# Attention pipeline schedule: value products two slots behind the scores, new order of work within a slot, and the dependent slot tables moved one later

A Trainium2 kernel in raw Bass, reviewed for correctness before it was run.

## The reference

~~~python
import numpy as np
import jax
import jax.numpy as jnp
def _softmax(x, axis=-1):
    return jax.nn.softmax(x, axis=axis)
def _gelu(x):
    return jax.nn.gelu(x, approximate=True)
def _silu(x):
    return jax.nn.silu(x)
def _sigmoid(x):
    return jax.nn.sigmoid(x)
def _layernorm(x, axis=-1, eps=1e-05):
    m = jnp.mean(x, axis=axis, keepdims=True)
    v = jnp.var(x, axis=axis, keepdims=True)
    return (x - m) / jnp.sqrt(v + eps)
def _scatter_add(tgt, idx, src, axis=0):
    return tgt.at[idx].add(src)
def _segment_sum(src, seg, n):
    return jax.ops.segment_sum(src, seg, n)
kernel_name = 'mk_sandwich_d1_jaxref_r4_d11921'
def setup_inputs(seed: int=0):
    np.random.seed(seed)
    _w = jnp.asarray
    def _L0_attn_setup():
        import jax, jax.numpy as jnp
        import numpy as np
        B, N, D, H = (2, 512, 256, 16)
        HD = D // H
        SCALING = (D / H) ** 0.5
        EPS = 1e-05
        key = jax.random.key(seed)
        k1, k2, k3 = jax.random.split(key, 3)
        return {'z': jax.random.normal(k1, (B, N, D), dtype=jnp.float32), 'ln_scale': jnp.ones((D,), dtype=jnp.float32), 'ln_bias': jnp.zeros((D,), dtype=jnp.float32), 'w_qkv': jax.random.normal(k2, (D, 3 * D), dtype=jnp.float32) * D ** (-0.5), 'w_proj': jax.random.normal(k3, (D, D), dtype=jnp.float32) * D ** (-0.5), 'b_proj': jnp.zeros((D,), dtype=jnp.float32)}
    _L0_attn_in = _L0_attn_setup()
    def _L0_ffn_setup():
        import jax, jax.numpy as jnp
        import numpy as np
        EPS = 1e-05
        def _ln(x, g, b):
            mu = jnp.mean(x, axis=-1, keepdims=True)
            var = jnp.mean(jnp.square(x - mu), axis=-1, keepdims=True)
            return (x - mu) * jax.lax.rsqrt(var + EPS) * g + b
        def _forward(x, index_b, index_t, sw1, sb1, sw2, sb2, sw3, sb3, s_ln_g, s_ln_b, sg_w, sg_b, eg_w, eg_b, exp_bias, ew1, eb1, ew2, eb2, ew3, eb3, sel_ln_g, sel_ln_b):
            x1 = jnp.einsum('btd,hd->bth', x, sw1) + sb1
            x2 = jnp.einsum('btd,hd->bth', x, sw2) + sb2
            sh = _ln(jax.nn.silu(x1) * x2, s_ln_g, s_ln_b)
            shared_out = jnp.einsum('bth,dh->btd', sh, sw3) + sb3
            x_moe = x[index_b, index_t]
            shared_scores = jax.nn.sigmoid(x_moe @ sg_w.T + sg_b)
            expert_scores = jax.nn.sigmoid(x_moe @ eg_w.T + eg_b)
            top1_idx = jnp.argmax(expert_scores + exp_bias, axis=-1)
            top1_score = jnp.take_along_axis(expert_scores, top1_idx[:, None], axis=-1)
            weights = jax.nn.softmax(jnp.concatenate([shared_scores, top1_score], axis=-1), axis=-1)
            shared_w, expert_w = (weights[:, 0], weights[:, 1])
            shared_moe_out = shared_out[index_b, index_t] * shared_w[:, None]
            h1 = jnp.einsum('md,ehd->meh', x_moe, ew1) + eb1
            h2 = jnp.einsum('md,ehd->meh', x_moe, ew2) + eb2
            z = _ln(jax.nn.silu(h1) * h2, sel_ln_g, sel_ln_b)
            out_all = jnp.einsum('meh,edh->med', z, ew3) + eb3
            expert_out = jnp.take_along_axis(out_all, top1_idx[:, None, None], axis=1)[:, 0]
            expert_moe_out = expert_out * expert_w[:, None]
            final_out = shared_out.at[index_b, index_t].set(shared_moe_out + expert_moe_out)
            return final_out
        B, T, D, E, H, M = (2, 512, 256, 8, 128, 512)
        key = jax.random.key(seed)
        ks = jax.random.split(key, 24)
        s = 0.02
        inp = {}
        inp['x'] = jax.random.normal(ks[0], (B, T, D), jnp.float32)
        flat = jnp.arange(M, dtype=jnp.int32) * 2
        inp['index_b'] = flat // T
        inp['index_t'] = flat % T
        inp['sw1'] = jax.random.normal(ks[1], (H, D), jnp.float32) * s
        inp['sb1'] = jnp.zeros((H,), jnp.float32)
        inp['sw2'] = jax.random.normal(ks[2], (H, D), jnp.float32) * s
        inp['sb2'] = jnp.zeros((H,), jnp.float32)
        inp['sw3'] = jax.random.normal(ks[3], (D, H), jnp.float32) * s
        inp['sb3'] = jnp.zeros((D,), jnp.float32)
        inp['s_ln_g'] = jnp.ones((H,), jnp.float32)
        inp['s_ln_b'] = jnp.zeros((H,), jnp.float32)
        inp['sg_w'] = jax.random.normal(ks[4], (1, D), jnp.float32) * s
        inp['sg_b'] = jnp.zeros((1,), jnp.float32)
        inp['eg_w'] = jax.random.normal(ks[5], (E, D), jnp.float32) * s
        inp['eg_b'] = jnp.zeros((E,), jnp.float32)
        inp['exp_bias'] = jnp.zeros((E,), jnp.float32)
        inp['ew1'] = jax.random.normal(ks[6], (E, H, D), jnp.float32) * s
        inp['eb1'] = jnp.zeros((E, H), jnp.float32)
        inp['ew2'] = jax.random.normal(ks[7], (E, H, D), jnp.float32) * s
        inp['eb2'] = jnp.zeros((E, H), jnp.float32)
        inp['ew3'] = jax.random.normal(ks[8], (E, D, H), jnp.float32) * s
        inp['eb3'] = jnp.zeros((E, D), jnp.float32)
        inp['sel_ln_g'] = jnp.ones((H,), jnp.float32)
        inp['sel_ln_b'] = jnp.zeros((H,), jnp.float32)
        return inp
    _L0_ffn_in = _L0_ffn_setup()
    _d = {'L0_attn_z': _L0_attn_in['z'], 'L0_attn_ln_scale': _L0_attn_in['ln_scale'], 'L0_attn_ln_bias': _L0_attn_in['ln_bias'], 'L0_attn_w_qkv': _L0_attn_in['w_qkv'], 'L0_attn_w_proj': _L0_attn_in['w_proj'], 'L0_attn_b_proj': _L0_attn_in['b_proj'], 'L0_ffn_index_b': _L0_ffn_in['index_b'], 'L0_ffn_index_t': _L0_ffn_in['index_t'], 'L0_ffn_sw1': _L0_ffn_in['sw1'], 'L0_ffn_sb1': _L0_ffn_in['sb1'], 'L0_ffn_sw2': _L0_ffn_in['sw2'], 'L0_ffn_sb2': _L0_ffn_in['sb2'], 'L0_ffn_sw3': _L0_ffn_in['sw3'], 'L0_ffn_sb3': _L0_ffn_in['sb3'], 'L0_ffn_s_ln_g': _L0_ffn_in['s_ln_g'], 'L0_ffn_s_ln_b': _L0_ffn_in['s_ln_b'], 'L0_ffn_sg_w': _L0_ffn_in['sg_w'], 'L0_ffn_sg_b': _L0_ffn_in['sg_b'], 'L0_ffn_eg_w': _L0_ffn_in['eg_w'], 'L0_ffn_eg_b': _L0_ffn_in['eg_b'], 'L0_ffn_exp_bias': _L0_ffn_in['exp_bias'], 'L0_ffn_ew1': _L0_ffn_in['ew1'], 'L0_ffn_eb1': _L0_ffn_in['eb1'], 'L0_ffn_ew2': _L0_ffn_in['ew2'], 'L0_ffn_eb2': _L0_ffn_in['eb2'], 'L0_ffn_ew3': _L0_ffn_in['ew3'], 'L0_ffn_eb3': _L0_ffn_in['eb3'], 'L0_ffn_sel_ln_g': _L0_ffn_in['sel_ln_g'], 'L0_ffn_sel_ln_b': _L0_ffn_in['sel_ln_b']}
    _x0 = _d['L0_attn_z']
    _d['L0_attn_z'] = jax.random.normal(jax.random.fold_in(jax.random.key(seed), 1), (4, 1024, 256), dtype=_x0.dtype)
    del _x0
    return _d
def reference(L0_attn_z, L0_attn_ln_scale, L0_attn_ln_bias, L0_attn_w_qkv, L0_attn_w_proj, L0_attn_b_proj, L0_ffn_index_b, L0_ffn_index_t, L0_ffn_sw1, L0_ffn_sb1, L0_ffn_sw2, L0_ffn_sb2, L0_ffn_sw3, L0_ffn_sb3, L0_ffn_s_ln_g, L0_ffn_s_ln_b, L0_ffn_sg_w, L0_ffn_sg_b, L0_ffn_eg_w, L0_ffn_eg_b, L0_ffn_exp_bias, L0_ffn_ew1, L0_ffn_eb1, L0_ffn_ew2, L0_ffn_eb2, L0_ffn_ew3, L0_ffn_eb3, L0_ffn_sel_ln_g, L0_ffn_sel_ln_b):
    def _L0_attn_ref(z, ln_scale, ln_bias, w_qkv, w_proj, b_proj):
        import jax, jax.numpy as jnp
        import numpy as np
        B, N, D, H = (2, 512, 256, 16)
        HD = D // H
        SCALING = (D / H) ** 0.5
        EPS = 1e-05
        b, n, d = z.shape
        mu = jnp.mean(z, axis=-1, keepdims=True)
        var = jnp.mean(jnp.square(z - mu), axis=-1, keepdims=True)
        zn = (z - mu) / jnp.sqrt(var + EPS) * ln_scale + ln_bias
        qkv = zn @ w_qkv
        qkv5 = qkv.reshape(b, n, H, HD, 3)
        q = jnp.transpose(qkv5[..., 0], (0, 2, 1, 3))
        k = jnp.transpose(qkv5[..., 1], (0, 2, 1, 3))
        v = jnp.transpose(qkv5[..., 2], (0, 2, 1, 3))
        scores = jnp.einsum('bhqd,bhkd->bhqk', q, k) / SCALING
        att = jax.nn.softmax(scores, axis=-1)
        out = jnp.einsum('bhal,bhlv->bhav', att, v)
        out = jnp.transpose(out, (0, 2, 1, 3)).reshape(b, n, d)
        out = out @ w_proj + b_proj
        return z + out
    def _L0_ffn_ref(x, index_b, index_t, sw1, sb1, sw2, sb2, sw3, sb3, s_ln_g, s_ln_b, sg_w, sg_b, eg_w, eg_b, exp_bias, ew1, eb1, ew2, eb2, ew3, eb3, sel_ln_g, sel_ln_b):
        import jax, jax.numpy as jnp
        import numpy as np
        EPS = 1e-05
        def _ln(x, g, b):
            mu = jnp.mean(x, axis=-1, keepdims=True)
            var = jnp.mean(jnp.square(x - mu), axis=-1, keepdims=True)
            return (x - mu) * jax.lax.rsqrt(var + EPS) * g + b
        def _forward(x, index_b, index_t, sw1, sb1, sw2, sb2, sw3, sb3, s_ln_g, s_ln_b, sg_w, sg_b, eg_w, eg_b, exp_bias, ew1, eb1, ew2, eb2, ew3, eb3, sel_ln_g, sel_ln_b):
            x1 = jnp.einsum('btd,hd->bth', x, sw1) + sb1
            x2 = jnp.einsum('btd,hd->bth', x, sw2) + sb2
            sh = _ln(jax.nn.silu(x1) * x2, s_ln_g, s_ln_b)
            shared_out = jnp.einsum('bth,dh->btd', sh, sw3) + sb3
            x_moe = x[index_b, index_t]
            shared_scores = jax.nn.sigmoid(x_moe @ sg_w.T + sg_b)
            expert_scores = jax.nn.sigmoid(x_moe @ eg_w.T + eg_b)
            top1_idx = jnp.argmax(expert_scores + exp_bias, axis=-1)
            top1_score = jnp.take_along_axis(expert_scores, top1_idx[:, None], axis=-1)
            weights = jax.nn.softmax(jnp.concatenate([shared_scores, top1_score], axis=-1), axis=-1)
            shared_w, expert_w = (weights[:, 0], weights[:, 1])
            shared_moe_out = shared_out[index_b, index_t] * shared_w[:, None]
            h1 = jnp.einsum('md,ehd->meh', x_moe, ew1) + eb1
            h2 = jnp.einsum('md,ehd->meh', x_moe, ew2) + eb2
            z = _ln(jax.nn.silu(h1) * h2, sel_ln_g, sel_ln_b)
            out_all = jnp.einsum('meh,edh->med', z, ew3) + eb3
            expert_out = jnp.take_along_axis(out_all, top1_idx[:, None, None], axis=1)[:, 0]
            expert_moe_out = expert_out * expert_w[:, None]
            final_out = shared_out.at[index_b, index_t].set(shared_moe_out + expert_moe_out)
            return final_out
        return _forward(x, index_b, index_t, sw1, sb1, sw2, sb2, sw3, sb3, s_ln_g, s_ln_b, sg_w, sg_b, eg_w, eg_b, exp_bias, ew1, eb1, ew2, eb2, ew3, eb3, sel_ln_g, sel_ln_b)
    x = L0_attn_z
    x = x + _layernorm(_L0_attn_ref(_layernorm(x, axis=-1), L0_attn_ln_scale, L0_attn_ln_bias, L0_attn_w_qkv, L0_attn_w_proj, L0_attn_b_proj), axis=-1)
    x = x + _layernorm(_L0_ffn_ref(_layernorm(x, axis=-1), L0_ffn_index_b, L0_ffn_index_t, L0_ffn_sw1, L0_ffn_sb1, L0_ffn_sw2, L0_ffn_sb2, L0_ffn_sw3, L0_ffn_sb3, L0_ffn_s_ln_g, L0_ffn_s_ln_b, L0_ffn_sg_w, L0_ffn_sg_b, L0_ffn_eg_w, L0_ffn_eg_b, L0_ffn_exp_bias, L0_ffn_ew1, L0_ffn_eb1, L0_ffn_ew2, L0_ffn_eb2, L0_ffn_ew3, L0_ffn_eb3, L0_ffn_sel_ln_g, L0_ffn_sel_ln_b), axis=-1)
    return x
_drawn_inputs = setup_inputs
def setup_inputs(seed=0):
    import zlib
    import numpy as np
    out = dict(_drawn_inputs(seed))
    spreads = {'L0_attn_ln_scale': (1.0, 0.6),
     'L0_attn_ln_bias': (0.0, 0.1),
     'L0_attn_b_proj': (0.0, 0.1),
     'L0_ffn_sb1': (0.0, 0.1),
     'L0_ffn_sb2': (0.0, 0.1),
     'L0_ffn_sb3': (0.0, 0.1),
     'L0_ffn_s_ln_g': (1.0, 0.2),
     'L0_ffn_s_ln_b': (0.0, 0.1),
     'L0_ffn_eg_b': (0.0, 0.1),
     'L0_ffn_exp_bias': (0.0, 0.1),
     'L0_ffn_eb1': (0.0, 0.1),
     'L0_ffn_eb2': (0.0, 0.1),
     'L0_ffn_eb3': (0.0, 0.1),
     'L0_ffn_sel_ln_g': (1.0, 0.6),
     'L0_ffn_sel_ln_b': (0.0, 0.759)}
    factors = {'L0_ffn_sg_w': 8.0}
    for name, (base, spread) in spreads.items():
        noise = np.random.default_rng([zlib.crc32(name.encode()), seed]).standard_normal(out[name].shape)
        drawn = base * np.exp(spread * noise) if base else spread * noise
        out[name] = jnp.asarray(drawn.astype(out[name].dtype))
    for name, factor in factors.items():
        out[name] = (out[name] * factor).astype(out[name].dtype)
    return out
~~~

## The kernel before

This version passed the check below.

Parts that the change does not touch are left out, as marked.

~~~python
import struct
from contextlib import ExitStack
import concourse.bass as bass
from concourse import mybir
P = 128
B, N, D = 4, 1024, 256
H, HD = 16, 16
E, F = 8, 128
M = 512
NT = N // P
KD = D // P
EPS = 1e-5
GH = 4
G = H // GH
HALF = 512
NH = N // HALF
HU = G * NH
QT = HALF // P
KR = 3 * HD
KS = HD - 2
KM = KR + KS + 2
VS = HD + 1
VW = 32
MT = M // P
PRODUCTS = [(0, 0), (1, 0), (0, 1), (1, 1)]
STACK = [(par, HD if r < 3 else KS, 64 * par + r * HD, k, q) for r, (k, q) in enumerate(PRODUCTS) for par in range(2)]
TOP = 2.0 ** 13
MAX_ROW = 2.0 ** 15
ONES = struct.unpack("<f", struct.pack("<HH", 0x3F80, 0x3F80))[0]
SL = HU * NT
NS = B * SL
LEAD = 12
SLOTS = NS + LEAD + 3
QK_LEAD = (4, 5, 6, 7)
QK_AT = (2, 2, 4, 4)
Z_AT = ((18, 18, 20, 20), (9, 9, 17, 17))
V_AT = (25, 25, 49, 49)
P_AT = (19, 19, 21, 21)
QK_NEXT_AT = (33, 33, 35, 35)
X_AT = (41, 41, 42, 42)
H_AT = (44, 44, 47, 47)
U_AT = (57, 57)
W_AT = (59, 59, 61, 61)
MT_AT = (2, 9, 17, 25, 33, 41, 49, 57)
Z_STATS = ((9, 10), (2, 2))
Y_STATS = (21, 21, 25, 25)
X_STATS = (33, 35)
F_AT = ((4, 4), (0, 1))
D_AT = (43, 51, 14, 19)
ROWS = 16 * (1 + GH)
def ring_order():
    at = {-1: [("z", 0, i) for i in (0, 2, 1, 3)] + [("qk", 0, c, h) for c in range(2) for h in range(NH)]
          + [("v", 0, i) for i in range(4)]}
    for t in range(SLOTS):
        w, tau = divmod(t, SL)
        e = t - LEAD
        fill = []
        def add(ok, at, *keys):
            fill.extend(key for key, slot in zip(keys, at) if ok and slot == tau)
        add(1 <= w < B, QK_AT, *(("qk", w, c, h) for c in (2, 3) for h in range(NH)))
        add(w + 1 < B, Z_AT[w > 0], *(("z", w + 1, i) for i in range(4)))
        add(1 <= w < B, P_AT, *(("p", w - 1, i) for i in range(4)))
        add(w + 1 < B, V_AT, *(("v", w + 1, i) for i in range(4)))
        add(w + 1 < B, QK_NEXT_AT, *(("qk", w + 1, c, h) for c in range(2) for h in range(NH)))
        add(1 <= w < B, X_AT, *(("x", w - 1, i) for i in range(4)))
        add(1 <= w < B, H_AT, *(("h", w - 1, i) for i in range(4)))
        add(1 <= w < B, U_AT, *(("u", w - 1, i) for i in range(2)))
        add(1 <= w < B, W_AT, *(("w", w - 1, i) for i in range(4)))
        mt = [("mt", t // 8 - 1)] if tau in MT_AT and 0 <= t // 8 - 1 < B * HU else []
        pairs = [[("max", t, j) for j in js] if t < NS else [] for js in ((0, 1), (2, 3))]
        at[t] = mt + fill + pairs[0] + pairs[1] if e >= 0 else pairs[0] + mt + fill + pairs[1]
    last = B - 1
    at[SLOTS] = ([("p", last, i) for i in range(4)]
                 + [("x", last, 0), ("x", last, 2), ("h", last, 0), ("h", last, 1), ("x", last, 1), ("x", last, 3)]
                 + [("h", last, 2), ("h", last, 3), ("gate",), ("mh", 0), ("mh", 1), ("oh",), ("te", 0), ("tg",)]
                 + [("mw", i) for i in range(2)] + [("u", last, i) for i in range(2)] + [("te", 1)]
                 + [("w", last, i) for i in range(4)])
    return at
RING_AT = ring_order()
RING = [item for t in range(-1, SLOTS + 1) for item in RING_AT[t]]
R_INDEX = {item: i for i, item in enumerate(RING)}
BY_ACT = ("z", "qk", "v", "x", "u", "te", "tg")
ADDED = ("p", "h", "w")
def by_act(key):
    return key[0] in BY_ACT or key[0] in ADDED and key[1] < B - 1
TAKEN = {}
for _item in RING:
    _who = by_act(_item)
    TAKEN[_item] = (_who, sum(1 for k in TAKEN if TAKEN[k][0] == _who))
X_LOADS = [("pre", 0), ("pre", 1), ("pre", 2), ("post", 0), ("pre", 3), ("post", 1), ("post", 2), ("post", 3)]
def slots_of(tau, at):
    return [i for i, slot in enumerate(at) if slot == tau]
def max_item(t, j):
    p = (t % 8) * 2 + j // 2
# ... lines 95 to 98 left out
def build(nc, x, ln_params, w_q, w_k, w_v, w_proj, b_proj, index_b, index_t, sw12, sb12, sw3, sb3,
          hidden_ln, gate_w, gate_b, exp_bias, ew12, ebias12, ew3, eb3, out):
    f32, bf16, f16, i32, u32 = mybir.dt.float32, mybir.dt.bfloat16, mybir.dt.float16, mybir.dt.int32, mybir.dt.uint32
    ALU, ACT, AX = mybir.AluOpType, mybir.ActivationFunctionType, mybir.AxisListType
    x1_dram = nc.dram_tensor("x1_scratch", [B * N, D], f32, kind="Internal").ap()
    over_dram = nc.dram_tensor("reciprocal_scratch", [B * HU, GH * HALF], f32, kind="Internal").ap()
# ... lines 105 to 108 left out
    with ExitStack() as ctx:
        def sb(name, shape, dt=f32):
            return ctx.enter_context(nc.sbuf_tensor(name, shape, dt))
        def sem(name):
            return ctx.enter_context(nc.semaphore(name))
# ... lines 114 to 130 left out
        prob = sb("prob", [P, 2, GH, HALF])
        oT = sb("oT", [P, 2, HALF])
        wq = sb("wq", [P, KD, D])
        wk = sb("wk", [P, KD, D])
# ... lines 135 to 158 left out
        LN = ["z", "y", "x", "u", "f", "m", "g", "e", "o"]
        mv = {k: sb("mv_" + k, [P, NT, 2]) for k in LN}
        lv = {k: sb("lv_" + k, [P, NT]) for k in LN}
        neg = {k: sb("neg_" + k, [P, B if k == "z" else 1, NT]) for k in LN[:5]}
        rstd = {k: sb("rstd_" + k, [P, B if k == "z" else 1, NT]) for k in LN}
        lv2, rstd2, rr, vn, r12 = (sb(n, [P, NT]) for n in ("lv2", "rstd2", "rr", "vn", "r12"))
        idx_in = sb("idx_in", [P, 2, MT], i32)
# ... lines 166 to 199 left out
        sbuf2 = [ctx.enter_context(nc.psum_tensor(f"sc{i}", [P, 2 * HALF], f32)) for i in range(2)]
        ring = [ctx.enter_context(nc.psum_tensor(f"ring{i}", [P, HALF], f32)) for i in range(3)]
        obank = ctx.enter_context(nc.psum_tensor("obank", [P, HALF], f32))
# ... lines 203 to 313 left out
        C_FIRST = 16 * len(first_loads)
        C_ALL = 16 * len(const_loads)
        PACK = [16 * len(STACK), 16 * len(STACK) * NH]
        LARGEST = [item for item in STACK if item[1] == HD]
        REST = [item for item in STACK if item[1] < HD]
        K0 = Q0 = 16 * len(LARGEST)
        def packed(a, k):
            return PACK[a] * k - (Q0 if a == 1 else K0)
        def x_count(kind, b):
            return 16 * (X_LOADS.index((kind, b)) + 1)
        @block.sync
        def _(sp):
            def load_x(b):
                sp.dma_start(x_sb[:, :, :], x_tiles[b, :, :, :]).then_inc(s_xin, 16)
            def pack_step(b, c, i):
                for n in range(2 * i, 2 * i + 2):
                    if n in (0, len(STACK)):
                        sp.wait_ge(s_second, 2 * KD * b + c + (n > 0) + 1)
                        if b > 0:
                            sp.wait_ge(s_av, SL * (b - 1) + (SL // 2 if c < 2 else SL))
                    par, dims, row, k, q = STACK[n if n < len(STACK) else (n - len(STACK)) // NH]
                    rows, h0, src = slice(row, row + dims), c // 2 * 4, slice(par * 64, par * 64 + dims * 4)
                    if n < len(STACK):
                        sp.dma_start(kp[rows, h0:h0 + 4, :], parts[src, 0, k, :]).then_inc(s_pack[0], 16)
                    else:
                        qh = n % NH
                        sp.dma_start(qp[rows, qh, h0:h0 + 4, :],
                                     parts[src, 1, q, qh * HALF:(qh + 1) * HALF]).then_inc(s_pack[1], 16)
            def result_rows(u):
                b, g, qh = u // HU, u % HU // NH, u % NH
                row, cols = GH * HD * (g % 2), slice(qh * HALF, (qh + 1) * HALF)
                sp.wait_ge(s_oT, u + 1)
                if u >= NH:
                    sp.wait_ge(s_recip, u - 1)
                sp.dma_start(total[:, qh, :], oT[HD:P:VW, qh, :]).then_inc(s_total[qh], 16)
                if u % HU == 0 and b > 0:
                    sp.wait_ge(r_full, R_INDEX["p", b - 1, 3] + 1)
                for i in range(GH):
                    sp.dma_start(yA[row + i * HD:row + (i + 1) * HD, g // 2, cols],
                                 oT[i * VW:i * VW + HD, qh, :]).then_inc(s_rows[qh], 16)
            def reciprocals_out(u):
                sp.wait_ge(s_recip, u + 1)
                sp.dma_start(over_dram[u, :].rearrange("(p n) -> p n", p=P), over[:, u % NH, :]).then_inc(s_over[u % NH], 16)
            def reciprocals_in(u):
                b, g, qh = u // HU, u % HU // NH, u % NH
                n = 4 * b + 2 * (g // 2) + qh
                row = GH * HD * (g % 2)
# ... lines 361 to 363 left out
                sp.dma_start(sums[row:row + GH * HD, qh, :],
                             over_dram[u, :].rearrange("(i o n) -> i o n", i=GH, o=1).to_broadcast([GH, HD, HALF]))\
                  .then_inc(s_rows[qh], 16)
            sp.dma_start(x_sb[:, 0:4, :], x_tiles[0, :, 0:4, :]).then_inc(s_xhalf, 16)
            sp.dma_start(x_sb[:, 4:8, :], x_tiles[0, :, 4:8, :]).then_inc(s_xin, 16)
# ... lines 369 to 403 left out
                  .then_inc(s_pack[1], 16)
            sp.wait_ge(s_fixed, 64)
            sp.wait_ge(s_norm["z"], 1)
            load_x(1)
            for t in range(SLOTS):
                w, tau = divmod(t, SL)
                if tau in MT_AT and 0 <= t // 8 - 1 < B * HU:
                    u = t // 8 - 1
                    g, qh = u % HU // NH, u % NH
                    sp.wait_ge(rv_free, TAKEN["mt", u][1] + 1)
                    first = g * GH // 2
                    for par in range(2):
                        for j in range(2):
                            row = 64 * par + KM - 2 + j
                            sp.dma_start(qp[row:row + 1, qh, first:first + 2, :],
                                         mp[GH // 2 * QT * par:GH // 2 * QT * (par + 1), u % 2, j, :])\
                              .then_inc(s_mrow[u % 2], 16)
                for u in range(B * HU):
                    first = 8 * u + 8 + LEAD + (4 if u % HU == 0 else 1)
                    if t == first and u < B * HU - 1:
                        result_rows(u)
                    if t == first + 3 and u < B * HU - 1:
                        reciprocals_out(u)
                    if t == first + 4 and u < B * HU - 1:
                        reciprocals_in(u)
                if w < B and 12 <= tau < 24:
                    pack_step(w, 2, tau - 12)
                if w + 1 < B and 46 <= tau < 58:
                    pack_step(w + 1, 0, tau - 46)
                if 1 <= w < B and tau == 11:
                    if w + 1 < B:
                        sp.wait_ge(s_norm["z"], w + 2)
                    else:
                        sp.wait_ge(s_x1, w - 1)
                    load_x(w - 1)
                if 1 <= w < B and tau == 32:
                    sp.wait_ge(s_x1, w)
# ... lines 441 to 459 left out
            last = B - 1
            sp.wait_ge(s_av, NS)
            sp.dma_start(we12, ew12.rearrange("(k p) e f -> p k e f", p=P)).then_inc(s_we, 16)
            sp.dma_start(we3, ew3).then_inc(s_we, 16)
# ... lines 464 to 472 left out
        def _(pool):
# ... lines 474 to 476 left out
            pool.wait_ge(s_iota, 1)
            nc.gpsimd.affine_select(out=ident[:, :], in_=ident[:, :], compare_op=ALU.not_equal, fill=1.0,
                                    base=0, pattern=[[-1, P]], channel_multiplier=1).then_inc(s_made, 1)
            nc.gpsimd.memset(vaug[:, :, :, :], 0.0).then_inc(s_small, 1)
# ... lines 481 to 540 left out
            def add(kind, b, i):
# ... lines 542 to 545 left out
                if kind == "p":
                    nc.gpsimd.tensor_tensor(x1[:, t, :], x1[:, t, :], zn[:, t, :], ALU.add).then_inc(s_added[kind], 1)
                else:
                    nc.gpsimd.tensor_tensor(hid[:, t, :], hid[:, t, :], {"h": b12, "w": b3}[kind][:, :]
                                            .rearrange("p (o d) -> p o d", o=1).to_broadcast([P, 2, D]),
                                            ALU.add).then_inc(s_added[kind], 1)
            def over_sums(b, kk, qh):
                u = HU * b + (2 * kk + 1) * NH + qh
                cols = slice(qh * HALF, (qh + 1) * HALF)
                pool.wait_ge(s_rows[qh], ROWS * (u // NH + 1))
                nc.gpsimd.tensor_tensor(yA[:, kk, cols], yA[:, kk, cols], sums[:, qh, :], ALU.mult).then_inc(s_div, 1)
            def second_part(b, c):
# ... lines 558 to 577 left out
            for t in range(SLOTS):
                w, tau = divmod(t, SL)
                if tau == (4 if w == 0 else 3) and w < B:
                    second_part(w, 2)
                if tau == (11 if w == 0 else 4) and w + 1 < B:
                    z_chain(w + 1)
                if tau == (6 if w == 0 else 5) and w < B:
                    second_part(w, 3)
                if w == B - 1 and tau == 5:
                    pool.wait_ge(r_full, R_INDEX["qk", B - 1, 3, 1] + 1)
                    nc.gpsimd.memset(wx, 0.0).then_inc(s_wxz, 1)
                if 2 <= w <= B and tau == (6 if w < B else F_AT[1][1]):
                    mean_of("f", w - 2, 0, D)
                    rstd_of("f", w - 2, 0, NT, 0)
# ... lines 592 to 597 left out
                if tau in D_AT:
                    kk, qh = divmod(D_AT.index(tau), NH)
                    if 0 <= w - kk and w - kk < B and (w, qh) != (B, 1):
                        over_sums(w - kk, kk, qh)
# ... lines 602 to 634 left out
            step(nc.gpsimd.memset(pick, 0.0))
            nc.gpsimd.affine_select(out=pick, in_=pick, compare_op=ALU.not_equal, fill=1.0, base=0,
                                    pattern=[[-1, E], [0, P]], channel_multiplier=1).then_inc(s_wide, 1)
            pool.wait_ge(s_pickb, 1)
# ... lines 639 to 669 left out
        def _(sc):
# ... lines 671 to 678 left out
            def ring_item(key):
# ... lines 680 to 687 left out
                elif kind == "qk":
# ... lines 689 to 692 left out
                    if n >= 2 and b == 0:
                        sc.wait_ge(s_lead, i + 1)
                        src, taken, count = sbuf2[i // 2][:, i % 2 * HALF:(i % 2 + 1) * HALF], s_leadfree, i + 1
                    else:
                        src, taken, count = take_r(*key), ra_free, TAKEN[key][1] + 1
                    if h == 0 and n == 0:
# ... lines 699 to 708 left out
                    sc.wait_ge(taken, count)
                    nc.scalar.activation(parts[:, c % 2, 0, half], qkf[:, half], ACT.Copy).then_inc(s_part, 1)
                elif kind == "v":
                    i = key[2]
                    src = take_r(*key)
                    if i == 0 and b >= 2:
                        sc.wait_ge(s_av, SL * (b - 1))
                    if i == 0 and b == 0:
                        sc.wait_ge(s_vset, 1)
                    nc.scalar.activation(
                        vaug[:, b % 2, 2 * i:2 * i + 2, 0:VS * H].rearrange("p t (h c) -> p t h c", c=VS)[:, :, :, 0:HD],
                        src[:, :].rearrange("p (t h d) -> p t h d", t=2, h=H), ACT.Copy).then_inc(ra_free, 1)
                elif kind == "x":
                    evac_T(yT, key, key[2])
                elif kind == "u":
                    evac_T(yT, key, key[2], hln[:, 0:1], hln[:, 1:2])
                elif kind in ADDED:
# ... lines 726 to 730 left out
                    elif kind == "w" and key[2] == 0:
                        sc.wait_ge(s_hc, 4 * b + 4)
                    dst = zn if kind == "p" else hid
                    nc.scalar.activation(dst[:, 2 * key[2]:2 * key[2] + 2, :].rearrange("p t d -> p (t d)"), src[:, :],
                                         ACT.Copy).then_inc(ra_free, 1)
            def tanh(n, t0, T):
                nc.scalar.activation(act[:, t0:t0 + T, :], hid[:, t0:t0 + T, 0:F], ACT.Tanh, scale=0.5)\
# ... lines 738 to 746 left out
            for key in RING_AT[-1]:
                if key[0] != "v":
                    ring_item(key)
            for part in range(2):
                if part == 0:
                    sc.wait_ge(s_part, 4)
                else:
                    sc.wait_ge(s_second, 2)
                for par, dims, row, k, q in LARGEST:
                    if par == 0 and q == part:
                        nc.scalar.dma_start(qp[row:row + dims, 0, 0:4, :],
                                            parts[par * 64:par * 64 + dims * 4, 1, q, 0:HALF]).then_inc(s_q0, 16)
                for i in range(2 * part, 2 * part + 2):
                    ring_item(("v", 0, i))
            sc.wait_ge(s_const, C_ALL)
            for t in range(SLOTS):
                w, tau = divmod(t, SL)
                e = t - LEAD
                for key in RING_AT[t]:
                    if by_act(key):
                        ring_item(key)
                if t in QK_LEAD:
                    i = QK_LEAD.index(t)
                    ring_item(("qk", 0, 2 + i // NH, i % NH))
                for a in range(2):
                    if 0 <= e < NS:
                        if e == 0 and a == 0:
                            sc.wait_ge(s_power, 4)
                        if e >= 2 and a == 0:
                            sc.wait_ge(s_av, e - 1)
                        sc.wait_ge(s_full, 2 * e + a + 1)
                        nc.scalar.activation(prob[:, e % 2, 2 * a:2 * a + 2, :].rearrange("p g n -> p (g n)"),
                                             sbuf2[a][:, :], ACT.Exp, scale=unscale[:, 0:1]).then_inc(s_free, 1)
                if e % 8 == 0 and 0 < e <= NS:
                    u = e // 8 - 1
                    sc.wait_ge(s_av, 8 * u + 8)
                    if u >= NH:
                        sc.wait_ge(s_rows[u % NH], ROWS * (u // NH))
                    nc.scalar.activation(oT[:, u % 2, :], obank[:, :], ACT.Copy).then_inc(s_oT, 1)
                if 1 <= w < B and tau in (46, 48):
                    i = int(tau == 48)
                    sc.wait_ge(s_added["h"], 4 * (w - 1) + 2 * i + 2)
                    tanh(2 * (w - 1) + i, 4 * i, 4)
            last = B - 1
            for key in RING_AT[SLOTS]:
                if key[0] == "x":
                    ring_item(key)
            for kk in range(KD):
                sc.wait_ge(s_tfull, kk + 1)
                nc.scalar.activation(zT[:, kk, 0:M], sbuf2[0][:, kk * M:(kk + 1) * M], ACT.Identity)\
                    .then_inc(s_tfree, 1)
            sc.wait_ge(rv_free, TAKEN["gate",][1] + 1)
            nc.scalar.activation(gexp[:, :, :], gate[:, :, :], ACT.Tanh, scale=0.5).then_inc(s_ge, 1)
            sc.wait_ge(rv_free, TAKEN["oh",][1] + 1)
            nc.scalar.activation(ohT, ohTb[0:E, :], ACT.Copy).then_inc(s_oh, 1)
            sc.wait_ge(rv_free, TAKEN["h", last, 3][1] + 1)
            tanh(2 * last, 0, NT)
# ... lines 804 to 822 left out
        def _(pe):
            def open_r(*key):
                i = R_INDEX[key]
                if i >= 3:
                    by_act, n = TAKEN[RING[i - 3]]
                    pe.wait_ge(ra_free if by_act else rv_free, n + 1)
                return ring[i % 3]
            def open_s(i):
                if i >= 2:
                    pe.wait_ge(s_free, i - 1)
                else:
                    pe.wait_ge(s_leadfree, 2 * i + 2)
                return sbuf2[i % 2]
# ... lines 836 to 848 left out
            def keys_or_queries(dst, c, h):
                w, mt = (wk, wq)[c % 2], c // 2
                for k in range(KD):
                    ins = nc.tensor.matmul(dst[:, :], w[:, k, mt * P:(mt + 1) * P], zT[:, k, h * HALF:(h + 1) * HALF],
                                           start=(k == 0), stop=(k == KD - 1))
                return ins
            def ring_item(key):
                kind, b = key[0], key[1]
                if kind == "z":
                    if b == 0 and key[2] == 0:
                        pe.wait_ge(s_zhalf, 1)
                    if key[2] == (1 if b == 0 else 0):
                        pe.wait_ge(s_norm["z"], b + 1)
                    transpose_in(key, zn, key[2] // NH, key[2] % NH)
                elif kind == "qk":
                    c, h = key[2], key[3]
                    if c == 0 and h == 0 and b == 0:
                        pe.wait_ge(ra_free, TAKEN["z", 0, 2][1] + 1)
                    if c == 0 and h == (1 if b == 0 else 0):
                        pe.wait_ge(ra_free, TAKEN["z", b, 3][1] + 1)
                    keys_or_queries(open_r(*key), c, h).then_inc(r_full, 1)
# ... lines 870 to 883 left out
                elif kind == "h":
                    if key[2] == 0:
                        pe.wait_ge(ra_free, TAKEN["x", b, 2 if b == B - 1 else 3][1] + 1)
                    if key[2] == 2 and b == B - 1:
                        pe.wait_ge(ra_free, TAKEN["x", b, 3][1] + 1)
# ... lines 889 to 909 left out
            for t in range(SLOTS):
                e = t - LEAD
                def max_products(js):
                    u = t // 8
                    g, qh = u % HU // NH, u % NH
                    if t % (SL // 2) == 0 and js[0] == 0:
                        k = t // (SL // 2)
                        if k == 0:
                            pe.wait_ge(s_k0, K0)
                            pe.wait_ge(s_q0, Q0)
                        else:
                            pe.wait_ge(s_pack[0], packed(0, k + 1))
                            pe.wait_ge(s_pack[1], packed(1, k + 1))
                    if t == SL // HU and js[0] == 0:
                        pe.wait_ge(s_pack[1], packed(1, 1))
                    for j in js:
                        h, qt, kh = max_item(t, j)
                        rows, h = slice(64 * (h % 2), 64 * (h % 2) + KR), (g * GH + h) // 2
                        dst = open_r("max", t, j)
                        nc.tensor.matmul(dst[:, :], qp[rows, qh, h, qt * P:(qt + 1) * P],
                                         kp[rows, h, kh * HALF:(kh + 1) * HALF],
                                         start=True, stop=True).then_inc(r_full, 1)
                def scores(a):
                    u, kt = e // 8, e % 8
                    g, qh = u % HU // NH, u % NH
                    dst = open_s(2 * e + a)
                    if e == 0 and a == 0:
# ... lines 937 to 945 left out
                    ins.then_inc(s_full, 1)
                def value_product(v):
                    u, kt = v // 8, v % 8
                    b, g = u // HU, u % HU // NH
                    if kt == 0 and u > 0:
                        pe.wait_ge(s_oT, u)
                    if v % SL == 0:
                        pe.wait_ge(ra_free, TAKEN["v", b, 3][1] + 1)
                    pe.wait_ge(s_free, 2 * v + 2)
                    for i in range(GH):
                        c0 = (g * GH + i) * VS
                        ins = nc.tensor.matmul(obank[i * VW:(i + 1) * VW, :], vaug[:, b % 2, kt, c0:c0 + VW],
                                               prob[:, v % 2, i, :], start=(kt == 0), stop=(kt == NT - 1))
                    ins.then_inc(s_av, 1)
                def items():
                    for key in RING_AT[t]:
                        if key[0] == "mt":
                            u = key[1]
                            dst = open_r("mt", u)
                            pe.wait_ge(s_nm, u + 1)
                            nc.tensor.transpose(dst[0:GH * QT, 0:P], nm[:, u % 2, :], ident[:, :]).then_inc(r_full, 1)
                        elif key[0] != "max":
                            ring_item(key)
                if e >= 0:
                    items()
                if t < NS:
                    max_products(range(0, 2))
                if 0 <= e < NS:
                    scores(0)
                    scores(1)
                if e < 0:
                    items()
                if t in QK_LEAD:
                    i = QK_LEAD.index(t)
                    keys_or_queries(sbuf2[i // 2][:, i % 2 * HALF:(i % 2 + 1) * HALF], 2 + i // NH, i % NH)\
                        .then_inc(s_lead, 1)
                if 0 <= e - 1 < NS:
                    value_product(e - 1)
                if t < NS:
                    max_products(range(2, 4))
            last = B - 1
            row = GH * HD
            def last_p(i, ts):
                dst = open_r("p", last, i) if ts[0] == 0 else ring[R_INDEX["p", last, i] % 3]
                for t in ts:
                    out_t, m = dst[:, t * D:(t + 1) * D], slice((2 * i + t) * P, (2 * i + t + 1) * P)
                    nc.tensor.matmul(out_t, yA[:, 0, m], wp[:, 0, :], start=True, stop=False)
                    if i < 2:
                        ins = nc.tensor.matmul(out_t, yA[:, 1, m], wp[:, 1, :], start=False, stop=True)
                    else:
                        m4 = slice((2 * i + t) * P - HALF, (2 * i + t + 1) * P - HALF)
                        nc.tensor.matmul(out_t, yA[0:row, 1, m], wp[0:row, 1, :], start=False, stop=False)
                        ins = nc.tensor.matmul(out_t, oT[:, 1, m4], wx, start=False, stop=True)
                if ts[-1] == 1:
                    ins.then_inc(r_full, 1)
            pe.wait_ge(s_div, 4 * last + 3)
            last_p(0, (0,))
            pe.wait_ge(s_oT, B * HU)
            for c in range(GH):
                ins = nc.tensor.matmul(by_token[:, c * GH:(c + 1) * GH], oT[:, 1, c * P:(c + 1) * P], ident[:, HD:P:VW],
                                       start=True, stop=True)
            ins.then_inc(s_sum4, 1)
# ... lines 1008 to 1021 left out
            for key in RING_AT[SLOTS]:
                if key[0] == "x" or key[0] == "h" and key[2] < 3:
                    ring_item(key)
            pe.wait_ge(s_norm["m"], 1)
            pe.wait_ge(s_free, 2 * NS)
            for kk in range(KD):
                for t in range(MT):
# ... lines 1029 to 1120 left out
        def _(ve):
# ... lines 1122 to 1176 left out
            def ring_item(key):
                kind = key[0]
                if kind == "max":
                    t, j = key[1], key[2]
                    u, n = t // 8, max_column(t, j)
                    src = take_r(*key)
                    nc.vector.tensor_reduce(mx[:, u % 2, n:n + 1], src[:, :], AX.X, ALU.max).then_inc(rv_free, 1)
                    if t % 8 == 7 and j == 3:
                        ve.wait_ge(rv_free, TAKEN[key][1] + 1)
                        nc.vector.tensor_reduce(nm[:, u % 2, :], mx[:, u % 2, :].rearrange("p (n k) -> p n k", k=2),
                                                AX.X, ALU.max, negate=True).then_inc(s_nm, 1)
                elif kind == "mt":
                    u = key[1]
                    src = take_r(*key)
# ... lines 1191 to 1215 left out
            ve.wait_ge(s_bound, 2)
            nc.vector.tensor_reduce(wmax[:, :], sbuf2[0][:, 0:2 * D].rearrange("p (a d) -> p a d", a=2), AX.X, ALU.max)\
                .then_inc(s_wmax, 1)
            ve.wait_ge(s_idxin, 32)
# ... lines 1220 to 1233 left out
            nc.vector.tensor_copy(iota[:, :], iotai[:, :]).then_inc(s_idx, 1)
            ve.wait_ge(s_wroot, 1)
            nc.vector.tensor_scalar(power[:, :].bitcast(i32), wroot[:, :].bitcast(i32), 0x7F800000, None, ALU.bitwise_and)\
                .then_inc(s_power, 1)
            ve.wait_ge(s_power, 1)
            nc.vector.tensor_scalar(scale[:, :], power[:, :], TOP, None, ALU.mult).then_inc(s_scale, 1)
            nc.vector.tensor_tensor(wmax[:, 0:1], power[:, 0:1], power[:, 1:2], ALU.mult).then_inc(s_power, 1)
            ve.wait_ge(s_power, 2)
            nc.vector.reciprocal(wmax[:, 1:2], wmax[:, 0:1]).then_inc(s_power, 1)
            ve.wait_ge(s_power, 3)
            nc.vector.tensor_scalar(unscale[:, 0:1], wmax[:, 1:2], 0.25 / TOP ** 2, None, ALU.mult).then_inc(s_power, 1)
            for c in range(2):
                second_part(0, c)
            ve.wait_ge(s_const, C_ALL)
            for t in range(SLOTS):
                w, tau = divmod(t, SL)
                e = t - LEAD
                for key in RING_AT[t]:
                    if key[0] == "mt" or e < 0 and key[0] == "max" and key[2] < 2:
                        ring_item(key)
                if w + 1 < B:
                    for i in slots_of(tau, Z_STATS[w > 0]):
                        if i == 0:
                            ve.wait_ge(s_xin, x_count("pre", w + 1))
                            ve.wait_ge(s_rstd["z"], w + 1)
                        ins = stats_of("z", x_sb, 4 * i, 4, D)
                        if i == 1:
                            ins.then_inc(s_stats["z"], 1)
                if 2 <= w <= B:
                    for i in slots_of(tau, F_AT[w == B]):
                        ve.wait_ge(s_added["w"], 4 * (w - 2) + 2 * i + 2)
                        if i == 0:
                            ve.wait_ge(s_mean["u"], w - 1)
                        ins = stats_of("f", hid, 4 * i, 4, D)
                        if i == 1:
                            ins.then_inc(s_stats["f"], 1)
                if 1 <= w < B:
                    for i in slots_of(tau, Y_STATS):
                        ve.wait_ge(s_added["p"], 4 * (w - 1) + i + 1)
                        if i == 0 and w > 1:
                            ve.wait_ge(s_mean["f"], w - 1)
                        ins = stats_of("y", x1, 2 * i, 2, D)
                        if i == 3:
                            ins.then_inc(s_stats["y"], 1)
                    for i in slots_of(tau, X_STATS):
                        ve.wait_ge(s_x1, w)
                        ins = stats_of("x", x1, 4 * i, 4, D)
                        if i == 1:
                            ins.then_inc(s_stats["x"], 1)
                for u in range(B * HU - 1):
                    if t == 8 * u + 8 + LEAD + (6 if u % HU == 0 else 3):
                        reciprocals(u)
                if t == SLOTS - 5:
                    ve.wait_ge(s_rows[1], ROWS * (B * HU // NH - 1))
                    half = yA[0:GH * HD, KD - 1, HALF:N]
                    nc.vector.tensor_tensor(half, half, sums[0:GH * HD, 1, :], ALU.mult).then_inc(s_div64, 1)
                if 1 <= w < B and tau in (47, 49):
                    n = int(tau == 49)
                    gate_first(2 * (w - 1) + n, act[:, 4 * n:4 * n + 4, :], hid[:, 4 * n:4 * n + 4, 0:F])
                    gate_second(2 * (w - 1) + n, act[:, 4 * n:4 * n + 4, :], hid[:, 4 * n:4 * n + 4, F:2 * F])
                if 1 <= w < B and tau == 49:
                    ve.wait_ge(s_mean["x"], w)
                    for i in range(2):
                        ve.wait_ge(s_hc, 4 * (w - 1) + 2 * i + 2)
                        ins = stats_of("u", act, 4 * i, 4, F)
                    ins.then_inc(s_stats["u"], 1)
                for key in RING_AT[t]:
                    if key[0] == "max" and (e >= 0 or key[2] >= 2):
                        ring_item(key)
            last = B - 1
            ve.wait_ge(s_wide, 1)
            nc.vector.tensor_copy(pickb[0:E, :, :], pick).then_inc(s_pickb, 1)
            ve.wait_ge(s_sum4, 1)
            ve.wait_ge(s_over[1], 16 * (B * HU // NH - 1))
            nc.vector.reciprocal(over[:, 1, :], by_token).then_inc(s_over4, 1)
            ve.wait_ge(s_over4, 1)
            for h in range(2):
                nc.vector.tensor_copy(sums[:, 1, h * HALF // 2:(h + 1) * HALF // 2].rearrange("p (n r) -> p n r", r=VW),
                                      over[:, 1, 2 * h * GH:2 * (h + 1) * GH].rearrange("p (n o) -> p n o", o=1)
                                      .to_broadcast([P, 2 * GH, VW])).then_inc(s_over4, 1)
            add_x1(last, 0)
            for h in range(2):
                ve.wait_ge(s_spread, h + 1)
                cols = slice(h * HALF // 2, (h + 1) * HALF // 2)
                nc.vector.tensor_tensor(oT[:, 1, cols], oT[:, 1, cols], by_row[h], ALU.mult).then_inc(s_odiv, 1)
            for i in range(4):
                h = i // 2
# ... lines 1321 to 1359 left out
            for c in range(MT):
                ins = nc.vector.max(top8[:, c, :], gsel[:, c, :])
            ins.then_inc(s_g, 1)
            ve.wait_ge(s_g, 4)
# ... lines 1364 to 1456 left out
def kernel(L0_attn_z, L0_attn_ln_scale, L0_attn_ln_bias, L0_attn_w_qkv, L0_attn_w_proj, L0_attn_b_proj,
# ... lines 1458 to 1488 left out
    args = [nc.dram_tensor(k, a.shape, mybir.dt.from_np(a.dtype), kind="ExternalInput").ap()
            for k, a in arrays.items()]
    args.append(nc.dram_tensor("out", (B, N, D), mybir.dt.float32, kind="ExternalOutput").ap())
# ... lines 1492 to 1495 left out
~~~

## The change

The change moves the tensor engine's use of the exponentials one slot later. The value product now runs two slots behind the scores, and each slot runs the max products first, then the ring items and the scores. The shared ring order, the scalar engine's copy of the output bank, the vector engine's reductions, and the slots for row transfers, reciprocals and softmax divisions follow, each normalisation step one slot later. The aim is fewer stalls between tensor and scalar engines with the same arithmetic.

~~~diff
--- before.py
+++ after.py
@@ -45,9 +45,9 @@
 Z_STATS = ((9, 10), (2, 2))
 Y_STATS = (21, 21, 25, 25)
 X_STATS = (33, 35)
 F_AT = ((4, 4), (0, 1))
-D_AT = (43, 51, 14, 19)
+D_AT = (44, 52, 15, 20)
 ROWS = 16 * (1 + GH)
 def ring_order():
     at = {-1: [("z", 0, i) for i in (0, 2, 1, 3)] + [("qk", 0, c, h) for c in range(2) for h in range(NH)]
           + [("v", 0, i) for i in range(4)]}
@@ -67,9 +67,9 @@
         add(1 <= w < B, U_AT, *(("u", w - 1, i) for i in range(2)))
         add(1 <= w < B, W_AT, *(("w", w - 1, i) for i in range(4)))
         mt = [("mt", t // 8 - 1)] if tau in MT_AT and 0 <= t // 8 - 1 < B * HU else []
         pairs = [[("max", t, j) for j in js] if t < NS else [] for js in ((0, 1), (2, 3))]
-        at[t] = mt + fill + pairs[0] + pairs[1] if e >= 0 else pairs[0] + mt + fill + pairs[1]
+        at[t] = pairs[0] + pairs[1] + mt + fill if e >= 0 else pairs[0] + mt + fill + pairs[1]
     last = B - 1
     at[SLOTS] = ([("p", last, i) for i in range(4)]
                  + [("x", last, 0), ("x", last, 2), ("h", last, 0), ("h", last, 1), ("x", last, 1), ("x", last, 3)]
                  + [("h", last, 2), ("h", last, 3), ("gate",), ("mh", 0), ("mh", 1), ("oh",), ("te", 0), ("tg",)]
@@ -418,9 +418,9 @@
                             sp.dma_start(qp[row:row + 1, qh, first:first + 2, :],
                                          mp[GH // 2 * QT * par:GH // 2 * QT * (par + 1), u % 2, j, :])\
                               .then_inc(s_mrow[u % 2], 16)
                 for u in range(B * HU):
-                    first = 8 * u + 8 + LEAD + (4 if u % HU == 0 else 1)
+                    first = 8 * u + 9 + LEAD + (4 if u % HU == 0 else 1)
                     if t == first and u < B * HU - 1:
                         result_rows(u)
                     if t == first + 3 and u < B * HU - 1:
                         reciprocals_out(u)
@@ -761,8 +761,14 @@
             sc.wait_ge(s_const, C_ALL)
             for t in range(SLOTS):
                 w, tau = divmod(t, SL)
                 e = t - LEAD
+                if e % 8 == 1 and 8 < e <= NS + 1:
+                    u = e // 8 - 1
+                    sc.wait_ge(s_av, 8 * u + 8)
+                    if u >= NH:
+                        sc.wait_ge(s_rows[u % NH], ROWS * (u // NH))
+                    nc.scalar.activation(oT[:, u % 2, :], obank[:, :], ACT.Copy).then_inc(s_oT, 1)
                 for key in RING_AT[t]:
                     if by_act(key):
                         ring_item(key)
                 if t in QK_LEAD:
@@ -776,14 +782,8 @@
                             sc.wait_ge(s_av, e - 1)
                         sc.wait_ge(s_full, 2 * e + a + 1)
                         nc.scalar.activation(prob[:, e % 2, 2 * a:2 * a + 2, :].rearrange("p g n -> p (g n)"),
                                              sbuf2[a][:, :], ACT.Exp, scale=unscale[:, 0:1]).then_inc(s_free, 1)
-                if e % 8 == 0 and 0 < e <= NS:
-                    u = e // 8 - 1
-                    sc.wait_ge(s_av, 8 * u + 8)
-                    if u >= NH:
-                        sc.wait_ge(s_rows[u % NH], ROWS * (u // NH))
-                    nc.scalar.activation(oT[:, u % 2, :], obank[:, :], ACT.Copy).then_inc(s_oT, 1)
                 if 1 <= w < B and tau in (46, 48):
                     i = int(tau == 48)
                     sc.wait_ge(s_added["h"], 4 * (w - 1) + 2 * i + 2)
                     tanh(2 * (w - 1) + i, 4 * i, 4)
@@ -965,25 +965,25 @@
                             pe.wait_ge(s_nm, u + 1)
                             nc.tensor.transpose(dst[0:GH * QT, 0:P], nm[:, u % 2, :], ident[:, :]).then_inc(r_full, 1)
                         elif key[0] != "max":
                             ring_item(key)
-                if e >= 0:
-                    items()
                 if t < NS:
                     max_products(range(0, 2))
-                if 0 <= e < NS:
-                    scores(0)
-                    scores(1)
                 if e < 0:
                     items()
                 if t in QK_LEAD:
                     i = QK_LEAD.index(t)
                     keys_or_queries(sbuf2[i // 2][:, i % 2 * HALF:(i % 2 + 1) * HALF], 2 + i // NH, i % NH)\
                         .then_inc(s_lead, 1)
-                if 0 <= e - 1 < NS:
-                    value_product(e - 1)
+                if 0 <= e - 2 < NS:
+                    value_product(e - 2)
                 if t < NS:
                     max_products(range(2, 4))
+                if e >= 0:
+                    items()
+                if 0 <= e < NS:
+                    scores(0)
+                    scores(1)
             last = B - 1
             row = GH * HD
             def last_p(i, ts):
                 dst = open_r("p", last, i) if ts[0] == 0 else ring[R_INDEX["p", last, i] % 3]
@@ -1248,9 +1248,9 @@
             for t in range(SLOTS):
                 w, tau = divmod(t, SL)
                 e = t - LEAD
                 for key in RING_AT[t]:
-                    if key[0] == "mt" or e < 0 and key[0] == "max" and key[2] < 2:
+                    if key[0] == "mt" or key[0] == "max" and (e >= 0 or key[2] < 2):
                         ring_item(key)
                 if w + 1 < B:
                     for i in slots_of(tau, Z_STATS[w > 0]):
                         if i == 0:
@@ -1280,9 +1280,9 @@
                         ins = stats_of("x", x1, 4 * i, 4, D)
                         if i == 1:
                             ins.then_inc(s_stats["x"], 1)
                 for u in range(B * HU - 1):
-                    if t == 8 * u + 8 + LEAD + (6 if u % HU == 0 else 3):
+                    if t == 8 * u + 9 + LEAD + (6 if u % HU == 0 else 3):
                         reciprocals(u)
                 if t == SLOTS - 5:
                     ve.wait_ge(s_rows[1], ROWS * (B * HU // NH - 1))
                     half = yA[0:GH * HD, KD - 1, HALF:N]
@@ -1297,9 +1297,9 @@
                         ve.wait_ge(s_hc, 4 * (w - 1) + 2 * i + 2)
                         ins = stats_of("u", act, 4 * i, 4, F)
                     ins.then_inc(s_stats["u"], 1)
                 for key in RING_AT[t]:
-                    if key[0] == "max" and (e >= 0 or key[2] >= 2):
+                    if e < 0 and key[0] == "max" and key[2] >= 2:
                         ring_item(key)
             last = B - 1
             ve.wait_ge(s_wide, 1)
             nc.vector.tensor_copy(pickb[0:E, :, :], pick).then_inc(s_pickb, 1)
~~~

## The check

The check is the build for the chip, then a run in the instruction-level simulator with its race detector on. The run must end, and the outputs must be finite and agree with the reference within bounds. The ways it can end:

A. it passes
B. a data race: two accesses to the same memory (SBUF, PSUM or DRAM) that nothing orders, a PSUM bank conflict among them
C. a semaphore race: a wait that different increments can meet, or an increment or clear that is not ordered with a wait and can change what the wait sees
D. deadlock or hang: instructions wait on each other for ever, whether the build finds the cycle, the simulator stops, or the run times out
E. NaN or inf turns up in an output or on the way
F. wrong values: finite, but they differ from the reference by more than the check allows
G. a read of memory that was never written or still holds another tile's data, or an access out of bounds
H. the build refuses the kernel: no space, an operand or instruction that the hardware rules do not allow, or a check of the builder such as low-precision accumulation
I. the chip stops the program with an error

## The review, before the run

Constants: `SL` = 64, `NS` = 256, `LEAD` = 12, `SLOTS` = 256 + 12 + 3 = 271. Every engine loop is `for t in range(SLOTS)`, so the last slot is t = 270, which is w = 4, tau = 14.

**Checked and found safe**
- Ring order: for e >= 0, `pairs[0] + pairs[1] + mt + fill` matches the PE order of max 0,1, then max 2,3, then `items()`. The vector engine takes max 0..3 and then mt. For e < 0 the old order remains on both sides, and t = 11 to 12 joins cleanly. `R_INDEX` and `TAKEN` derive from the same list.
- `prob`: exp e waits for `s_av` >= e-1, so value product e-2 is done. PE issues it in slot e before `scores`. Of the exponentials it needs only `s_free` >= 2(e-2)+2, so no cycle arises between the two.
- `sbuf2`: `open_s(2e+a)` waits for `s_free` >= 2e+a-1, which is exp (e-1, a).
- `obank`: value product 8u+7 runs at e = 8u+9. The scalar copy at the same e waits for `s_av` >= 8u+8. The next unit's first product, at e = 8u+10, waits for `s_oT`. The last value product (v = 255) and the copy for u = 31 fall at t = 269, inside the loop.
- `pack_step(w, 2, 0)` at tau 12 waits for `s_av` >= 64w, which PE now reaches at tau 13. PE needs nothing that SP issues after tau 12 to get there; the mt rows go out at tau 9.
- `result_rows(u)` at 8u+22 (8u+25 for the first unit of a batch) follows the copy at 8u+21. For u = 30, reciprocals fall at 264, and the out and in transfers at 265 and 266, all inside the loop.
- `oT` reuse: the copy for u waits for all `ROWS` increments of u-2, the last of them issued by slot 8u+13.
- For e >= 0 vector stats now follow max and mt of their slot. Neither of those waits for a fill item of the same slot, so no new cycle appears.
- Numerics, shapes and accumulation flags are unchanged.

**Least trusted: `D_AT = (44, 52, 15, 20)` at the end of the loop**

The pool engine runs `if tau in D_AT`, with `kk, qh = divmod(D_AT.index(tau), NH)`. Entry 2 is kk = 1, qh = 0, executed for batch w-1. For the last batch that means w = 4, so t = 256 + 15 = 271.

The loop ends at 270. The old value 14 gave t = 270, exactly the last slot. The guard `(w, qh) != (B, 1)` shows that (4, 0) was meant to run here. The change leaves `SLOTS` alone, so `over_sums(3, 1, 0)` is never issued.

Count of `s_div`: batches 0 to 2 give 4 each, making 12. Batch 3 gives kk = 0 for both halves (t = 236 and 244), making 14. The increment that would make 15 belongs to the lost call.

After its loop PE runs `pe.wait_ge(s_div, 4 * last + 3)`, which is `s_div` >= 15, before `last_p(0, (0,))`. The vector engine's division at `SLOTS - 5` increments `s_div64` instead, and u = 31 is normalised through `s_odiv`.

A replacement call after the pool loop is implausible. The version before would then have multiplied that half of `yA` twice, and it passed.

So PE stops at this wait. The vector engine's next tail step waits for `s_sum4`, which PE increments only later, and the remaining work stops with it. The run cannot reach wrong values from the undivided `yA`, because the wait comes before the matmul that reads it.

The remaining doubt is a race reported earlier in the run, for instance in pool tail code that had relied on the skipped `s_rows[0]` wait. The reordered accesses traced above all keep a semaphore.

Chances: A 3%, B 2%, C 1%, D 92%, E 0.5%, F 1%, G 0.3%, H 0.1%, I 0.1%.

Forecast: D

## The result

The version deadlocked.

~~~text
DeadlockException: Deadlock detected!
simulate(): machine quiescent with 22 timeline(s) still parked — deadlock:
  core 0 I-11899: parked on SemWait { wait: SyncWait { sync_type: semaphore, id: 192, ant_name: Some("last_sums_by_token"), wait_mode: sem_ge_imm, wait_value: Some(1), wait_reg: None }, receive_overhead_ns: 11 }
  core 0 I-1502: parked on SemWait { wait: SyncWait { sync_type: semaphore, id: 131, ant_name: Some("mean_y"), wait_mode: sem_ge_imm, wait_value: Some(4), wait_reg: None }, receive_overhead_ns: 35 }
  core 0 I-1504: parked on DeviceAcquire { device: Engine { engine: Pool, component: WAIT_STAGE }, role: OTHER, parts: DeviceParts { mask: 65535, mode: 0 } }
  core 0 I-1506: parked on DeviceAcquire { device: Engine { engine: Pool, component: WAIT_STAGE }, role: OTHER, parts: DeviceParts { mask: 65535, mode: 0 } }
  core 0 I-1508: parked on DeviceAcquire { device: Engine { engine: Pool, component: WAIT_STAGE }, role: OTHER, parts: DeviceParts { mask: 65535, mode: 0 } }
  core 0 I-1510: parked on DeviceAcquire { device: Engine { engine: Pool, component: WAIT_STAGE }, role: OTHER, parts: DeviceParts { mask: 65535, mode: 0 } }
  core 0 I-1512: parked on DeviceAcquire { device: Engine { engine: Pool, component: WAIT_STAGE }, role: OTHER, parts: DeviceParts { mask: 65535, mode: 0 } }
  core 0 I-1514: parked on DeviceAcquire { device: Engine { engine: Pool, component: WAIT_STAGE }, role: OTHER, parts: DeviceParts { mask: 65535, mode: 0 } }
  core 0 I-1516: parked on DeviceAcquire { device: Engine { engine: Pool, component: WAIT_STAGE }, role: OTHER, parts: DeviceParts { mask: 65535, mode: 0 } }
  core 0 I-1519: parked on DeviceAcquire { device: Engine { engine: Pool, component: WAIT_STAGE }, role: OTHER, parts: DeviceParts { mask: 65535, mode: 0 } }
  core 0 I-3338: parked on SemWait { wait: SyncWait { sync_type: semaphore, id: 118, ant_name: Some("ring_filled"), wait_mode: sem_ge_imm, wait_value: Some(1175), wait_reg: None }, receive_overhead_ns: 8 }
  core 0 I-3340: parked on DeviceAcquire { device: Engine { engine: Activation, component: WAIT_STAGE }, role: OTHER, parts: DeviceParts { mask: 65535, mode: 0 } }
  core 0 I-3342: parked on DeviceAcquire { device: Engine { engine: Activation, component: WAIT_STAGE }, role: OTHER, parts: DeviceParts { mask: 65535, mode: 0 } }
  core 0 I-3344: parked on DeviceAcquire { device: Engine { engine: Activation, component: WAIT_STAGE }, role: OTHER, parts: DeviceParts { mask: 65535, mode: 0 } }
[cut]
~~~

## The repair

A later version passed the same check. Against the failing version:

~~~diff
--- before.py
+++ after.py
@@ -24,19 +24,19 @@
 MT = M // P
 PRODUCTS = [(0, 0), (1, 0), (0, 1), (1, 1)]
 STACK = [(par, HD if r < 3 else KS, 64 * par + r * HD, k, q) for r, (k, q) in enumerate(PRODUCTS) for par in range(2)]
 TOP = 2.0 ** 13
 MAX_ROW = 2.0 ** 15
 ONES = struct.unpack("<f", struct.pack("<HH", 0x3F80, 0x3F80))[0]
 SL = HU * NT
 NS = B * SL
 LEAD = 12
-SLOTS = NS + LEAD + 3
+SLOTS = NS + LEAD + 4
 QK_LEAD = (4, 5, 6, 7)
 QK_AT = (2, 2, 4, 4)
 Z_AT = ((18, 18, 20, 20), (9, 9, 17, 17))
 V_AT = (25, 25, 49, 49)
 P_AT = (19, 19, 21, 21)
 QK_NEXT_AT = (33, 33, 35, 35)
 X_AT = (41, 41, 42, 42)
 H_AT = (44, 44, 47, 47)
 U_AT = (57, 57)
@@ -1277,19 +1277,19 @@
                             ins.then_inc(s_stats["y"], 1)
                     for i in slots_of(tau, X_STATS):
                         ve.wait_ge(s_x1, w)
                         ins = stats_of("x", x1, 4 * i, 4, D)
                         if i == 1:
                             ins.then_inc(s_stats["x"], 1)
                 for u in range(B * HU - 1):
                     if t == 8 * u + 9 + LEAD + (6 if u % HU == 0 else 3):
                         reciprocals(u)
-                if t == SLOTS - 5:
+                if t == SLOTS - 6:
                     ve.wait_ge(s_rows[1], ROWS * (B * HU // NH - 1))
                     half = yA[0:GH * HD, KD - 1, HALF:N]
                     nc.vector.tensor_tensor(half, half, sums[0:GH * HD, 1, :], ALU.mult).then_inc(s_div64, 1)
                 if 1 <= w < B and tau in (47, 49):
                     n = int(tau == 49)
                     gate_first(2 * (w - 1) + n, act[:, 4 * n:4 * n + 4, :], hid[:, 4 * n:4 * n + 4, 0:F])
                     gate_second(2 * (w - 1) + n, act[:, 4 * n:4 * n + 4, :], hid[:, 4 * n:4 * n + 4, F:2 * F])
                 if 1 <= w < B and tau == 49:
                     ve.wait_ge(s_mean["x"], w)
~~~

## Which parts matter

Each of these was run through the same check:

- only the part of the repair at lines 33 to 33 (from `SLOTS = NS + LEAD + 3`) of the failing version: passed the check
- only the part of the repair at lines 1286 to 1286 (from `if t == SLOTS - 5:`) of the failing version: deadlocked, as before

## Why

The fault is the new table `D_AT = (44, 52, 15, 20)` combined with an unchanged `SLOTS = NS + LEAD + 3`. The pool engine runs the softmax divisions inside `for t in range(SLOTS)`, when `if tau in D_AT:` holds.

Here `SL` is 64 and `NS` is 256, so `SLOTS` is 271 and the last slot is t = 270. That slot has w = 4 and tau = 14. Entry 2 of the table gives kk = 1 and qh = 0, and it works on batch w - 1. For batch 3 the call `over_sums(3, 1, 0)` therefore needs t = 4 * 64 + 15 = 271, which never comes. With the old entry 14 the call fell in slot 270, the last one.

**The count.** Each `over_sums` increments `s_div` once. Batches 0 to 2 give four each, and batch 3 gives two more for kk = 0 at t = 236 and 244. The total is 14.

**The order of events.**
- After its loop the tensor engine first runs `pe.wait_ge(s_div, 4 * last + 3)`, which asks for 15. In the printed code, the lost call is the one that would supply the fifteenth increment.
- Later in tensor code come `last_p(0, (0,))`, the `by_token` matmuls with `ins.then_inc(s_sum4, 1)`, and then the tail's "x" and "h" items.
- The vector tail runs `ve.wait_ge(s_sum4, 1)`. This fits the park on `last_sums_by_token` with value 1, although the line naming that semaphore is left out.
- The scalar tail starts with the first "x" item of `RING_AT[SLOTS]`. The ring holds 12 opening items, 1024 max items, 32 mt items and 102 fill items, so the tail begins at index 1170. Four "p" items follow, and `("x", last, 0)` has index 1174. Its fill count is 1175, exactly the value in the `ring_filled` park.

Scalar and vector thus wait for the tensor engine, which waits for an increment that was never issued. No cycle is needed for this hang.

The park on `mean_y` at 4 fits the fourth batch's "y" statistics never being produced. The code around that wait is left out.

**The repair.** `SLOTS = NS + LEAD + 4` makes 271 the last slot, so the lost call is issued and `s_div` reaches 15. That line alone passed the check. It is a cure, because the missing division of `yA` is now done. At t = 271 the visible tables add no ring item.

The change from `SLOTS - 5` to `SLOTS - 6` has nothing to do with the fault. It only keeps the vector division in slot 266. Alone, it moved that division to slot 265 and the kernel deadlocked as before. With the `SLOTS` line alone the division fell in slot 267, and the check passed.

**What stays open.** The printed list is cut, and the tensor engine's own park on `s_div` is not among its lines. The single-line run still ties the hang to the slot count. Keeping the old entry 14, with the call's own wait on `s_rows` holding the order, is not run.

## On a chip

A chip would hang as well: the tensor engine would wait on a count of 15 that no instruction ever completes, and the run would end in an execution timeout. This rests on the counts in the code and on the Trainium skill's page "Debugging Trainium Hangs", which lists unsatisfiable semaphore waits among the causes of kernel hangs.

## The review in hindsight

The review was right, and the deciding step was to turn the table entry into an absolute slot: "for the last batch that means w = 4, so t = 256 + 15 = 271", set against a last slot of 270. It then counted `s_div` to 14 and found the wait for 15 directly after the tensor engine's loop, which separates a hang from wrong values.

It also predicted that the vector engine would stop at `s_sum4`, which fits the park on `last_sums_by_token`. It did not work out the scalar engine's park, although the ring count gives 1175 from the printed tables.

Whether the pool's left-out tail issued the call instead was closed by inference: the earlier version would have multiplied the same half twice. The run with only the `SLOTS` line confirmed that inference. No real flaw appears in the parts the evidence reaches.

## What to carry to other kernels

When a schedule change moves table entries later, convert each entry to an absolute trip number for the last batch and compare it with the loop bound. An entry that sat in the final trip falls off the end without any message from the Python code. Then count the increments that remain against the first wait after the loop. Lengthening the loop can also shift anything written relative to its end, such as `t == SLOTS - 5`, so check those lines separately.
